# A change to a kernel

A Trainium2 kernel in Tile for eight cores. Each change is traced through the code before it is run; then its result is given, and at the end why.

## The inputs

From the reference program:

~~~python
kernel_name = 'mk_recurrent_d1_jaxref_r4_5c5fb3'
~~~

The reference program's inputs, by name, type and shape, before any split over the cores:

~~~text
L0_attn_x: bfloat16 [32, 512, 256]
L0_attn_x_proj_w: bfloat16 [64, 256]
L0_attn_dt_proj_w: bfloat16 [256, 32]
L0_attn_dt_proj_b: bfloat16 [256]
L0_attn_A_log: bfloat16 [256, 16]
L0_attn_D: bfloat16 [256]
L0_attn_x_proj_b_w: bfloat16 [64, 256]
L0_attn_dt_proj_b_w: bfloat16 [256, 32]
L0_attn_dt_proj_b_b: bfloat16 [256]
L0_attn_A_b_log: bfloat16 [256, 16]
L0_attn_D_b: bfloat16 [256]
L0_ffn_Wp1: bfloat16 [256, 128]
L0_ffn_bp1: bfloat16 [128]
L0_ffn_Wp2: bfloat16 [128, 8]
L0_ffn_bp2: bfloat16 [8]
L0_ffn_W1: bfloat16 [8, 256, 512]
L0_ffn_b1: bfloat16 [8, 512]
L0_ffn_W2: bfloat16 [8, 512, 256]
L0_ffn_b2: bfloat16 [8, 256]
L0_ffn_Wo: bfloat16 [256, 256]
L0_ffn_bo: bfloat16 [256]
~~~

## The kernel

This version passes the check below. Lines that stand in the diff are not repeated here, as marked.

~~~python
import concourse.bass as bass
import concourse.tile as tile
from concourse import mybir
from concourse.kernels.custom_comms.mesh import tile_mesh_allgather_device
F32 = mybir.dt.float32
BF = mybir.dt.bfloat16
ACTF = mybir.ActivationFunctionType
ALU = mybir.AluOpType
ET = mybir.EngineType
# ... lines 10 to 17 stand in the diff
    V, S, G, T, SY = nc.vector, nc.scalar, nc.gpsimd, nc.tensor, nc.sync
    from contextlib import ExitStack
    with ExitStack() as st:
# ... lines 21 to 194 stand in the diff
            lg = cst.tile([1, 4, 8], F32, name="lg")
# ... lines 196 to 205 stand in the diff
                b2 = cst.tile([128, 2], BF, name="b2_%d" % b)
                SY.dma_start(out=w1[:], in_=ins[Q + "W1"][bass.ds(e, 1), :, :].rearrange("e (h p) f -> p (e h) f", p=128))
                SY.dma_start(out=w2[:], in_=ins[Q + "W2"][bass.ds(e, 1), :, :].rearrange("e (h p) f -> p (e h) f", p=128))
                SY.dma_start(out=b1[:], in_=ins[Q + "b1"][bass.ds(e, 1), :].rearrange("e (h p) -> p (e h)", p=128))
# ... lines 210 to 354 stand in the diff
~~~

## The check

Each version is built for the chip and then run in the instruction-level simulator with its race detector on. The run must end, and the outputs must be finite and agree with the reference within bounds. A version can fail by a data race, a semaphore race, a deadlock, NaN or inf, wrong values, a read of memory that it has not written, or a refusal by the build. The simulator fills memory that was never written with NaN and refuses most reads of bytes that still belong to an earlier tile. Tile gives a tile its slot at its first write; tiles of one tag take their slots in the order in which the code first writes them, while other ready work may be reordered; a deadlock over slots is found when the kernel is built.

## Change 1, to the kernel above

~~~diff
--- before.py
+++ after.py
@@ -10,8 +10,16 @@
 NB, L, DI, NS, R = 4, 512, 256, 16, 32
 P = "L0_attn_"
 Q = "L0_ffn_"
+LA = 10
+SK = 6
 def input_shard_spec():
     return {"L0_attn_x": (("core_a", "core_b", "hbm"), None, None)}
+def is_b(g, k, s):
+    if g == 0 and k == 0 and s < 3:
+        return False
+    if g == 1 and k == 1 and s >= NS - 4:
+        return False
+    return s % 2 == 1
 def kernel(tc, ins, outs):
     nc = tc.nc
     x_in, out = ins[P + "x"], outs[0]
@@ -21,174 +29,221 @@
         cst = st.enter_context(tc.sbuf_pool(name="cst", bufs=1))
         big = st.enter_context(tc.sbuf_pool(name="big", bufs=2))
         wk = st.enter_context(tc.sbuf_pool(name="wk", bufs=2))
-        ap_ = st.enter_context(tc.sbuf_pool(name="ap", bufs=6))
-        hp = st.enter_context(tc.sbuf_pool(name="hp", bufs=4))
-        dgp = st.enter_context(tc.sbuf_pool(name="dgp", bufs=4))
+        ap_ = st.enter_context(tc.sbuf_pool(name="ap", bufs=LA))
+        hp = st.enter_context(tc.sbuf_pool(name="hp", bufs=6))
+        dgp = st.enter_context(tc.sbuf_pool(name="dgp", bufs=3))
+        drp = st.enter_context(tc.tile_pool(name="drp", bufs=1, space=bass.MemoryType.DRAM))
         bxp = st.enter_context(tc.psum_pool(name="bxp", bufs=2))
         yp = st.enter_context(tc.psum_pool(name="yp", bufs=1))
         mp = st.enter_context(tc.psum_pool(name="mp", bufs=2))
-        st.enter_context(tc.manual_schedule(engines={ET.PE, ET.Activation}))
+        st.enter_context(tc.manual_schedule(engines={ET.PE, ET.Activation, ET.DVE, ET.Pool}))
         def ps(shape, dt=F32):
             return mp.tile(shape, dt, name="m", tag="m")
-        xs = []
-        for g in range(2):
-            xg = big.tile([128, 8, DI], BF, name="xg")
-            for b in range(2):
-                SY.dma_start(out=xg[:, b * 4:b * 4 + 4, :], in_=x_in[g * 2 + b, :, :].rearrange("(j p) d -> p j d", p=128))
-            xs.append(xg)
-        pw = cst.tile([128, DI], BF, name="pw")
-        pbc = cst.tile([64, DI], BF, name="pbc")
-        for k, nm in enumerate(("x_proj_w", "x_proj_b_w")):
-            w = ins[P + nm]
-            S.dma_start(out=pw[k * 64:k * 64 + 32, :], in_=w[0:32, :])
-            S.dma_start(out=pw[k * 64 + 32:k * 64 + 64, :], in_=w[0:32, :])
-            S.dma_start(out=pbc[k * 32:k * 32 + 32, :], in_=w[32:64, :])
-        dtw = cst.tile([128, 2, 2, 2, R], BF, name="dtw")
+        xs = [cst.tile([128, 4, DI], BF, name="x%d" % b) for b in range(NB)]
+        def ldx(b):
+            SY.dma_start(out=xs[b][:], in_=x_in[b, :, :].rearrange("(j p) d -> p j d", p=128))
+        xl = cst.tile([4, DI], BF, name="xl")
+        pw = cst.tile([64, 2, DI], BF, name="pw")
+        dtw = cst.tile([128, 2, 2, R], BF, name="dtw")
         al = cst.tile([128, 2, 2, NS], BF, name="al")
         dsm = cst.tile([128, 2, 2, 2], BF, name="dsm")
-        for k, (a, b_, c, d_) in enumerate((("dt_proj_w", "A_log", "D", "dt_proj_b"), ("dt_proj_b_w", "A_b_log", "D_b", "dt_proj_b_b"))):
-            for dup in range(2):
-                S.dma_start(out=dtw[:, :, k, dup, :], in_=ins[P + a][:, :].rearrange("(h p) r -> p h r", p=128))
-            S.dma_start(out=al[:, :, k, :], in_=ins[P + b_][:, :].rearrange("(h p) r -> p h r", p=128))
-            S.dma_start(out=dsm[:, 0, k, :], in_=ins[P + c][:].rearrange("(h p) -> p h", p=128))
-            S.dma_start(out=dsm[:, 1, k, :], in_=ins[P + d_][:].rearrange("(h p) -> p h", p=128))
+        wp1 = cst.tile([128, 2, 128], BF, name="wp1")
+        wp2 = cst.tile([128, 8], BF, name="wp2")
+        bp1 = cst.tile([128, 1], BF, name="bp1")
+        bp2 = cst.tile([1, 8], BF, name="bp2")
+        wo = cst.tile([128, 2, DI], BF, name="wo")
+        bo = cst.tile([1, DI], BF, name="bo")
+        ldx(0)
+        S.dma_start(out=xl[:], in_=x_in[:, L - 1, :])
+        ldx(1)
+        S.dma_start(out=pw[:, 0, :], in_=ins[P + "x_proj_w"][:, :])
+        S.dma_start(out=pw[:, 1, :], in_=ins[P + "x_proj_b_w"][:, :])
+        SY.dma_start(out=wp1[:], in_=ins[Q + "Wp1"][:, :].rearrange("(h p) d -> p h d", p=128))
+        SY.dma_start(out=bp1[:], in_=ins[Q + "bp1"][:].unsqueeze(1))
+        names = (("dt_proj_w", "A_log", "D", "dt_proj_b"), ("dt_proj_b_w", "A_b_log", "D_b", "dt_proj_b_b"))
+        for k, (a, b_, c, d_) in enumerate(names):
+            SY.dma_start(out=dtw[:, :, k, :], in_=ins[P + a][:, :].rearrange("(h p) r -> p h r", p=128))
+            SY.dma_start(out=dsm[:, 1, k, :], in_=ins[P + d_][:].rearrange("(h p) -> p h", p=128))
+        SY.dma_start(out=wp2[:], in_=ins[Q + "Wp2"][:, :])
+        SY.dma_start(out=bp2[:], in_=ins[Q + "bp2"][:].unsqueeze(0))
+        for k, (a, b_, c, d_) in enumerate(names):
+            SY.dma_start(out=al[:, :, k, :], in_=ins[P + b_][:, :].rearrange("(h p) r -> p h r", p=128))
+            SY.dma_start(out=dsm[:, 0, k, :], in_=ins[P + c][:].rearrange("(h p) -> p h", p=128))
+        ldx(2)
+        ldx(3)
+        SY.dma_start(out=wo[:], in_=ins[Q + "Wo"][:, :].rearrange("(h p) d -> p h d", p=128))
+        SY.dma_start(out=bo[:], in_=ins[Q + "bo"][:].unsqueeze(0))
         ones = cst.tile([128, 128], BF, name="ones")
         ident = cst.tile([128, 128], BF, name="ident")
         identf = cst.tile([128, 128], F32, name="identf")
+        mhalf = cst.tile([128, 8], F32, name="mhalf")
+        mvx = cst.tile([128, 4, 5, 2], F32, name="mvx")
+        rsx = cst.tile([128, 4, 5], F32, name="rsx")
+        pre = cst.tile([128, 1], F32, name="pre")
         V.memset(ones[:], 1.0)
+        V.memset(mhalf[:], -0.5)
+        V.memset(mvx[:], 1.0)
+        S.activation(pre[:], mhalf[:, 0:1], ACTF.Gelu)
         G.affine_select(out=ident[:], in_=ones[:], pattern=[[1, 128]], compare_op=ALU.is_equal, fill=0.0, base=0, channel_multiplier=-1)
-        V.tensor_copy(identf[:], ident[:])
-        wo = cst.tile([128, 2, DI], BF, name="wo")
-        SY.dma_start(out=wo[:], in_=ins[Q + "Wo"][:, :].rearrange("(h p) d -> p h d", p=128))
-        bo = cst.tile([1, DI], BF, name="bo")
-        SY.dma_start(out=bo[:], in_=ins[Q + "bo"][:].unsqueeze(0))
-        wp1 = cst.tile([128, 2, 128], BF, name="wp1")
-        SY.dma_start(out=wp1[:], in_=ins[Q + "Wp1"][:, :].rearrange("(h p) d -> p h d", p=128))
-        wp2 = cst.tile([128, 8], BF, name="wp2")
-        SY.dma_start(out=wp2[:], in_=ins[Q + "Wp2"][:, :])
-        bp1 = cst.tile([128, 1], BF, name="bp1")
-        SY.dma_start(out=bp1[:], in_=ins[Q + "bp1"][:].unsqueeze(1))
-        bp2 = cst.tile([1, 8], BF, name="bp2")
-        SY.dma_start(out=bp2[:], in_=ins[Q + "bp2"][:].unsqueeze(0))
-        xl = cst.tile([4, DI], BF, name="xl")
-        SY.dma_start(out=xl[:], in_=x_in[:, L - 1, :])
-        eps = cst.tile([128, 1], F32, name="eps")
-        V.memset(eps[:], 1e-5)
+        G.tensor_copy(identf[:], ident[:])
+        def stat(xt, np_, mv):
+            bs = wk.tile([128, 6], F32, name="bs")
+            V.bn_stats(bs[:np_, :], xt)
+            V.bn_aggr(mv, bs[:np_, :])
+        def rstd(b, n):
+            v = wk.tile([128, 5], F32, name="ve")
+            V.tensor_scalar(v[:, 0:n], mvx[:, b, 0:n, 1], 1e-5, None, ALU.add)
+            G.tensor_tensor(rsx[:, b, 0:n], v[:, 0:n], mhalf[:, 0:n], ALU.pow)
+        xn = {}
+        def norm(b, j):
+            if j == 0:
+                xn[b] = wk.tile([128, 4, DI], BF, name="xn", tag="t2", bufs=3)
+            V.tensor_scalar(xn[b][:, j, :], xs[b][:, j, :], mvx[:, b, j, 0:1], rsx[:, b, j:j + 1], ALU.subtract, ALU.mult)
+        xnT = [cst.tile([128, 2, 1024], BF, name="xnT%d" % g) for g in range(2)]
+        def tpose(b, split):
+            g, o = b // 2, (b % 2) * 512
+            m = ps([128, 2, 4, 128], BF)
+            for h in range(2):
+                for j in range(4):
+                    T.transpose(m[:, h, j, :], xn[b][:, j, h * 128:h * 128 + 128], ident[:])
+            mm = m[:].rearrange("p h j t -> p h (j t)")
+            if split:
+                S.activation(xnT[g][:, 0, o:o + 512], mm[:, 0, :], ACTF.Copy)
+                V.tensor_copy(xnT[g][:, 1, o:o + 512], mm[:, 1, :])
+            else:
+                S.activation(xnT[g][:, :, o:o + 512], mm, ACTF.Copy)
+        pdT = cst.tile([128, 2, 64], BF, name="pdT")
+        pbT = cst.tile([128, 2, 64], BF, name="pbT")
+        dtwT = cst.tile([64, 2, 128], BF, name="dtwT")
+        Hh, Hl, BC = {}, {}, {}
+        BCs = [cst.tile([128, 8, 64], BF, name="BC%d" % g) for g in range(2)]
+        def hproj(b):
+            g, o = b // 2, (b % 2) * 512
+            m = ps([64, 512])
+            for h in range(2):
+                T.matmul(m[:], pdT[:, h, :], xnT[g][:, h, o:o + 512], start=(h == 0), stop=(h == 1))
+            Hh[b] = wk.tile([128, 512], BF, name="Hh", tag="t1", bufs=8)
+            Hl[b] = wk.tile([128, 512], BF, name="Hl", tag="t1", bufs=8)
+            S.activation(Hh[b][:64], m[:], ACTF.Copy)
+            V.tensor_tensor(Hl[b][:64], m[:], Hh[b][:64], ALU.subtract)
+        def bcproj(b, eng):
+            g = b // 2
+            m = ps([128, 4, 64])
+            for j in range(4):
+                jj = (b % 2) * 4 + j
+                for h in range(2):
+                    T.matmul(m[:, j, :], xnT[g][:, h, jj * 128:jj * 128 + 128], pbT[:, h, :], start=(h == 0), stop=(h == 1))
+            o = BCs[g][:, (b % 2) * 4:(b % 2) * 4 + 4, :]
+            if eng is V:
+                V.tensor_copy(o, m[:])
+            else:
+                S.activation(o, m[:], ACTF.Copy)
+        de = [[cst.tile([128, 2, 1024], F32, name="de%d%d" % (g, k)) for k in range(2)] for g in range(2)]
+        dsf = cst.tile([128, 2, 2, 2], F32, name="dsf")
+        def softplus(b, k, h):
+            g, o = b // 2, (b % 2) * 512
+            m = ps([128, 512])
+            q = slice(k * 32, k * 32 + 32)
+            T.matmul(m[:], dtwT[q, h, :], Hh[b][q, :], start=True, stop=False, tile_position=(k * 32, 0))
+            T.matmul(m[:], dtwT[q, h, :], Hl[b][q, :], start=False, stop=True, tile_position=(k * 32, 0))
+            S.activation(de[g][k][:, h, o:o + 512], m[:], ACTF.Softplus, bias=dsf[:, 1, k, h:h + 1])
+        uT = {}
+        def uts(g, k):
+            if (g, k) not in uT:
+                uT[g, k] = big.tile([128, 8, DI], BF, name="uT", bufs=3)
+            return uT[g, k]
+        def umul(eng, g, k, h, lo, n):
+            u = wk.tile([128, 1024], BF, name="u", tag="t2", bufs=3)
+            eng.tensor_tensor(u[:, 0:n], de[g][k][:, h, lo:lo + n], xnT[g][:, h, lo:lo + n], ALU.mult)
+            return u
+        def utr(u, eng, g, k, h, lo, n):
+            c = n // 128
+            m = ps([128, 8, 128], BF)
+            for j in range(c):
+                T.transpose(m[:, j, :], u[:, j * 128:j * 128 + 128], ident[:])
+            o = uts(g, k)[:, lo // 128:lo // 128 + c, h * 128:h * 128 + 128]
+            if eng is V:
+                V.tensor_copy(o, m[:, 0:c, :])
+            else:
+                S.activation(o, m[:, 0:c, :], ACTF.Copy)
+        CTd = [drp.tile([32, 1024], BF, name="CTd%d" % g) for g in range(2)]
+        def ctrows(g):
+            ct = wk.tile([128, 1024], BF, name="ct", tag="t2", bufs=3)
+            for b in range(2):
+                m = ps([32, 512])
+                for h in range(2):
+                    T.matmul(m[:], pbT[:, h, 32:64], xnT[g][:, h, b * 512:b * 512 + 512], start=(h == 0), stop=(h == 1))
+                S.activation(ct[:32, b * 512:b * 512 + 512], m[:], ACTF.Copy)
+                yield
+            SY.dma_start(out=CTd[g][:], in_=ct[:32])
+        stat(xs[0][:, 0, :], 128, mvx[:, 0, 0, :])
+        stat(xs[0][:, 1, :], 128, mvx[:, 0, 1, :])
+        stat(xl[:], 4, mvx[:4, 0, 4, :])
+        stat(xs[0][:, 2, :], 128, mvx[:, 0, 2, :])
+        stat(xs[0][:, 3, :], 128, mvx[:, 0, 3, :])
+        rstd(0, 5)
+        for j in range(4):
+            stat(xs[1][:, j, :], 128, mvx[:, 1, j, :])
+        rstd(1, 4)
+        m = ps([128, 2, 2, 64], BF)
+        for h in range(2):
+            for k in range(2):
+                T.transpose(m[:, h, k, :], pw[:, k, h * 128:h * 128 + 128], ident[:64, :64])
+        S.activation(pdT[:].rearrange("p h (k r) -> p h k r", k=2), m[:, :, :, 0:32], ACTF.Copy)
+        for h in range(2):
+            S.activation(pbT[:, h, :].rearrange("p (q k s) -> p k q s", q=2, k=2), m[:, h, :, 32:64].rearrange("p k (q s) -> p k q s", q=2), ACTF.Copy)
+        m = ps([64, 2, 128], BF)
+        for h in range(2):
+            T.transpose(m[:, h, :], dtw[:, h].rearrange("p k r -> p (k r)"), ident[:])
+        S.activation(dtwT[:], m[:], ACTF.Copy)
+        G.tensor_copy(dsf[:, 1], dsm[:, 1])
+        wp1f = cst.tile([128, 2, 128], F32, name="wp1f")
+        G.tensor_copy(wp1f[:], wp1[:])
+        bp1f = cst.tile([128, 1], F32, name="bp1f")
+        G.tensor_copy(bp1f[:], bp1[:])
+        for j in range(4):
+            norm(0, j)
+        xln = cst.tile([4, DI], F32, name="xln")
+        V.tensor_scalar(xln[:], xl[:], mvx[:4, 0, 4, 0:1], rsx[:4, 0, 4:5], ALU.subtract, ALU.mult)
+        tpose(0, True)
+        m = ps([128, 2, 4])
+        for h in range(2):
+            T.transpose(m[:, h, :], xln[:, h * 128:h * 128 + 128], identf[:4, :4])
+        xlT = cst.tile([128, 2, 4], F32, name="xlT")
+        V.tensor_copy(xlT[:], m[:])
+        for j in range(4):
+            norm(1, j)
+        hproj(0)
+        m = ps([128, 4])
+        for h in range(2):
+            T.matmul(m[:], wp1f[:, h, :], xlT[:, h, :], start=(h == 0), stop=(h == 1))
+        gl = cst.tile([128, 4], F32, name="gl")
+        S.activation(gl[:], m[:], ACTF.Gelu, bias=bp1f[:, 0:1])
+        tpose(1, True)
+        softplus(0, 0, 0)
+        hproj(1)
+        bcproj(0, V)
+        us = [umul(V, 0, 0, 0, 0, 512)]
+        softplus(1, 0, 0)
+        softplus(0, 0, 1)
+        softplus(1, 0, 1)
+        bcproj(1, V)
         aneg = cst.tile([128, 2, 2, NS], F32, name="aneg")
         S.activation(aneg[:], al[:], ACTF.Exp)
         V.tensor_scalar(aneg[:], aneg[:], -1.0, None, ALU.mult)
-        dsf = cst.tile([128, 2, 2, 2], F32, name="dsf")
-        V.tensor_copy(dsf[:], dsm[:])
-        dsum = cst.tile([128, 2], F32, name="dsum")
-        V.tensor_tensor(dsum[:], dsf[:, 0, 0, :], dsf[:, 0, 1, :], ALU.add)
-        diagd = cst.tile([128, 2, 128], BF, name="diagd")
-        for h in range(2):
-            V.tensor_scalar(diagd[:, h, :], ident[:], dsum[:, h:h + 1], None, ALU.mult)
-        pwT = cst.tile([128, 2, 128], BF, name="pwT")
-        pbT = cst.tile([128, 2, 64], BF, name="pbT")
-        m = ps([128, 2, 256], BF)
-        for h in range(2):
-            T.transpose(m[:, h, 0:128], pw[:, h * 128:h * 128 + 128], ident[:])
-            T.transpose(m[:, h, 128:192], pbc[:, h * 128:h * 128 + 128], ident[:64, :64])
-        V.tensor_copy(pwT[:], m[:, :, 0:128])
-        V.tensor_copy(pbT[:], m[:, :, 128:192])
-        dtwT = cst.tile([128, 2, 2, 128], BF, name="dtwT")
-        V.memset(dtwT[:], 0.0)
-        m = ps([128, 2, 128], BF)
-        for h in range(2):
-            T.transpose(m[:, h, :], dtw[:, h].rearrange("p a b r -> p (a b r)"), ident[:])
-        for k in range(2):
-            V.tensor_copy(dtwT[k * 64:k * 64 + 64, k], m[k * 64:k * 64 + 64])
-        bos = cst.tile([1, DI], BF, name="bos")
-        V.tensor_scalar(bos[:], bo[:], 0.3, None, ALU.mult)
-        def layernorm(xt, n, np_, odt, pool, nm):
-            mv = pool.tile([np_, n, 2], F32, name=nm + "mv")
-            for j in range(n):
-                bs = wk.tile([np_, 6], F32, name=nm + "bs")
-                V.bn_stats(bs[:], xt[:, j, :])
-                V.bn_aggr(mv[:, j, :], bs[:])
-            rs = pool.tile([np_, n], F32, name=nm + "rs")
-            S.activation(rs[:], mv[:, :, 1], ACTF.Ln, bias=eps[:np_, 0:1])
-            S.activation(rs[:], rs[:], ACTF.Exp, scale=-0.5)
-            xn = pool.tile([np_, n, DI], odt, name=nm + "xn", bufs=1)
-            for j in range(n):
-                V.tensor_scalar(xn[:, j, :], xt[:, j, :], mv[:, j, 0:1], rs[:, j:j + 1], ALU.subtract, ALU.mult)
-            return xn
-        state = [dict() for _ in range(2)]
-        def prep(g):
-            s_ = state[g]
-            xn = layernorm(xs[g], 8, 128, BF, wk, "g")
-            s_["xn"] = xn
-            yield
-            xnT = big.tile([128, 2, 1024], BF, name="xnT")
-            s_["xnT"] = xnT
-            for b in range(2):
-                m = ps([128, 2, 4, 128], BF)
-                for h in range(2):
-                    for j in range(4):
-                        T.transpose(m[:, h, j, :], xn[:, b * 4 + j, h * 128:h * 128 + 128], ident[:])
-                S.activation(xnT[:, :, b * 512:b * 512 + 512], m[:].rearrange("p h j t -> p h (j t)"), ACTF.Copy)
-                yield
-            H = wk.tile([128, 1024], BF, name="H")
-            for b in range(2):
-                m = ps([128, 512])
-                for h in range(2):
-                    T.matmul(m[:], pwT[:, h, :], xnT[:, h, b * 512:b * 512 + 512], start=(h == 0), stop=(h == 1))
-                S.activation(H[:, b * 512:b * 512 + 512], m[:], ACTF.Copy)
-                for k in range(2):
-                    q = slice(k * 64 + 32, k * 64 + 64)
-                    V.tensor_tensor(H[q, b * 512:b * 512 + 512], m[q, :], H[q, b * 512:b * 512 + 512], ALU.subtract)
-                yield
-            BC = big.tile([128, 8, 64], BF, name="BC")
-            s_["BC"] = BC
-            m = ps([128, 8, 64])
-            for j in range(8):
-                for h in range(2):
-                    T.matmul(m[:, j, :], xnT[:, h, j * 128:j * 128 + 128], pbT[:, h, :], start=(h == 0), stop=(h == 1))
-            S.activation(BC[:], m[:], ACTF.Copy)
-            yield
-            de = big.tile([128, 2, 2, 1024], F32, name="de")
-            s_["de"] = de
-            for k in range(2):
-                for h in range(2):
-                    for b in range(2):
-                        m = ps([128, 512])
-                        T.matmul(m[:], dtwT[:, k, h, :], H[:, b * 512:b * 512 + 512], start=True, stop=True)
-                        S.activation(de[:, k, h, b * 512:b * 512 + 512], m[:], ACTF.Softplus, bias=dsf[:, 1, k, h:h + 1])
-            yield
-            uT = big.tile([128, 2, 8, DI], BF, name="uT")
-            s_["uT"] = uT
-            for k in range(2):
-                for h in range(2):
-                    u = wk.tile([128, 1024], BF, name="u")
-                    G.tensor_tensor(u[:], de[:, k, h, :], xnT[:, h, :], ALU.mult)
-                    yield
-                    m = ps([128, 8, 128], BF)
-                    for j in range(8):
-                        T.transpose(m[:, j, :], u[:, j * 128:j * 128 + 128], ident[:])
-                    S.activation(uT[:, k, :, h * 128:h * 128 + 128], m[:], ACTF.Copy)
-                    yield
+        utr(us[0], V, 0, 0, 0, 0, 512)
+        u = umul(V, 0, 0, 0, 512, 512)
+        utr(u, V, 0, 0, 0, 512, 512)
         rt = {}
-        def router():
-            wp1f = cst.tile([128, 2, 128], F32, name="wp1f")
-            V.tensor_copy(wp1f[:], wp1[:])
+        def bg0():
+            u = umul(V, 0, 0, 1, 0, 512)
+            utr(u, V, 0, 0, 1, 0, 512)
+            u = umul(V, 0, 0, 1, 512, 512)
+            utr(u, V, 0, 0, 1, 512, 512)
             wp2f = cst.tile([128, 8], F32, name="wp2f")
             V.tensor_copy(wp2f[:], wp2[:])
-            bp1f = cst.tile([128, 1], F32, name="bp1f")
-            V.tensor_copy(bp1f[:], bp1[:])
             bp2f = cst.tile([1, 8], F32, name="bp2f")
             V.tensor_copy(bp2f[:], bp2[:])
-            xln = layernorm(xl[:].unsqueeze(1), 1, 4, F32, cst, "l")
-            m = ps([128, 2, 4])
-            for h in range(2):
-                T.transpose(m[:, h, :], xln[:, 0, h * 128:h * 128 + 128], identf[:4, :4])
-            xlT = cst.tile([128, 2, 4], F32, name="xlT")
-            V.tensor_copy(xlT[:], m[:])
-            m = ps([128, 4])
-            for h in range(2):
-                T.matmul(m[:], wp1f[:, h, :], xlT[:, h, :], start=(h == 0), stop=(h == 1))
-            gl = cst.tile([128, 4], F32, name="gl")
-            S.activation(gl[:], m[:], ACTF.Gelu, bias=bp1f[:, 0:1])
             m = ps([1, 4, 8])
             for b in range(NB):
                 T.matmul(m[:, b, :], gl[:, b:b + 1], wp2f[:], start=True, stop=True)
@@ -196,10 +251,23 @@
             V.tensor_tensor(lg[:], m[:], bp2f[:].unsqueeze(1).to_broadcast([1, 4, 8]), ALU.add)
             mx = cst.tile([1, 4, 8], F32, name="mx")
             ix = cst.tile([1, 4, 8], mybir.dt.uint32, name="ix")
+            for b in range(NB):
+                V.max_with_indices(mx[:, b, :], ix[:, b, :], lg[:, b, :])
+            rt["ix"] = ix
+            V.tensor_copy(dsf[:, 0], dsm[:, 0])
+            dsum = cst.tile([128, 2], F32, name="dsum")
+            V.tensor_tensor(dsum[:], dsf[:, 0, 0, :], dsf[:, 0, 1, :], ALU.add)
+            diagd = cst.tile([128, 2, 128], BF, name="diagd")
+            for h in range(2):
+                V.tensor_scalar(diagd[:, h, :], ident[:], dsum[:, h:h + 1], None, ALU.mult)
+            rt["diagd"] = diagd
+            bos = cst.tile([1, DI], BF, name="bos")
+            V.tensor_scalar(bos[:], bo[:], 0.3, None, ALU.mult)
+            rt["bos"] = bos
+        def wload():
             rt["W"] = []
             for b in range(NB):
-                V.max_with_indices(mx[:, b, :], ix[:, b, :], lg[:, b, :])
-                e = nc.sync.value_load(ix[0:1, b, 0:1], min_val=0, max_val=7)
+                e = nc.sync.value_load(rt["ix"][0:1, b, 0:1], min_val=0, max_val=7)
                 w1 = cst.tile([128, 2, 512], BF, name="w1_%d" % b)
                 w2 = cst.tile([128, 4, DI], BF, name="w2_%d" % b)
                 b1 = cst.tile([128, 4], BF, name="b1_%d" % b)
@@ -210,145 +278,269 @@
                 SY.dma_start(out=b2[:], in_=ins[Q + "b2"][bass.ds(e, 1), :].rearrange("e (h p) -> p (e h)", p=128))
                 b1f = cst.tile([128, 4], F32, name="b1f_%d" % b)
                 b2f = cst.tile([128, 2], F32, name="b2f_%d" % b)
+                rt["W"].append((w1, w2, b1f, b2f, b1, b2))
+        hold = [False]
+        gt = [cst.tile([128, 8, DI], BF, name="gt%d" % g) for g in range(2)]
+        def background():
+            yield from ctrows(0)
+            wload()
+            for b in (2, 3):
+                for j in range(4):
+                    stat(xs[b][:, j, :], 128, mvx[:, b, j, :])
+                    if j % 2:
+                        yield
+                rstd(b, 4)
+            yield
+            for b in (2, 3):
+                yield
+                for j in range(4):
+                    norm(b, j)
+                yield
+                yield
+                tpose(b, False)
+                yield
+                hproj_late(b)
+                yield
+            yield from spl()
+            for b in (2, 3):
+                bcproj(b, S)
+                yield
+            yield from ctrows(1)
+            for g, k in ((0, 1), (1, 0)):
+                yield from late_u(g, k)
+            yield from ffn()
+            while (0, 1) not in state_done:
+                yield
+            yield from late_u(1, 1)
+        Hlate = {}
+        def hproj_late(b):
+            hproj(b)
+        def spl():
+            hold[0] = True
+            todo = [(b, 1, h) for b in (0, 1) for h in range(2)] + [(b, k, h) for k in range(2) for b in (2, 3) for h in range(2)]
+            n = 0
+            for t in todo:
+                softplus(*t)
+                n += 1
+                if n % 2 == 0:
+                    yield
+            hold[0] = False
+        def late_u(g, k):
+            for h in range(2):
+                u = umul(G, g, k, h, 0, 1024)
+                yield
+                yield
+                utr(u, S, g, k, h, 0, 1024)
+                yield
+        def ffn():
+            for (w1, w2, b1f, b2f, b1, b2) in rt["W"]:
                 G.tensor_copy(b1f[:], b1[:])
                 G.tensor_scalar(b2f[:], b2[:], 0.3, 1.0, ALU.mult, ALU.mult)
-                rt["W"].append((w1, w2, b1f, b2f))
             yield
-        def ffn(g):
-            s_ = state[g]
-            xnT, xn = s_["xnT"], s_["xn"]
-            gt = big.tile([128, 8, DI], BF, name="gt", bufs=1)
-            s_["gt"] = gt
-            h1 = wk.tile([128, 2, 4, 512], BF, name="h1", bufs=1)
-            rr = wk.tile([128, 2, 2, 512], BF, name="rr", bufs=1)
-            th = wk.tile([128, 512], F32, name="th")
-            for b in range(2):
-                w1, w2, b1f, b2f = rt["W"][g * 2 + b]
+            hold[0] = True
+            for b in range(NB):
+                g, o = b // 2, (b % 2) * 512
+                w1, w2, b1f, b2f = rt["W"][b][:4]
+                h1 = wk.tile([128, 4, 512], BF, name="h1", bufs=1)
                 for f in range(4):
                     m = ps([128, 512])
                     for h in range(2):
-                        T.matmul(m[:], w1[:, h, f * 128:f * 128 + 128], xnT[:, h, b * 512:b * 512 + 512], start=(h == 0), stop=(h == 1))
-                    S.activation(h1[:, b, f, :], m[:], ACTF.Gelu, bias=b1f[:, f:f + 1])
-            yield
-            for b in range(2):
-                w1, w2, b1f, b2f = rt["W"][g * 2 + b]
+                        T.matmul(m[:], w1[:, h, f * 128:f * 128 + 128], xnT[g][:, h, o:o + 512], start=(h == 0), stop=(h == 1))
+                    S.activation(h1[:, f, :], m[:], ACTF.Gelu, bias=b1f[:, f:f + 1])
+                    if f % 2:
+                        yield
+                rr = wk.tile([128, 2, 512], BF, name="rr")
+                if b == NB - 1:
+                    hold[0] = False
                 for q in range(2):
                     m = ps([128, 512])
                     for f in range(4):
-                        T.matmul(m[:], w2[:, f, q * 128:q * 128 + 128], h1[:, b, f, :], start=(f == 0), stop=(f == 3))
-                    S.activation(rr[:, b, q, :], m[:], ACTF.Identity, scale=0.3, bias=b2f[:, q:q + 1])
+                        T.matmul(m[:], w2[:, f, q * 128:q * 128 + 128], h1[:, f, :], start=(f == 0), stop=(f == 3))
+                    S.activation(rr[:, q, :], m[:], ACTF.Identity, scale=0.3, bias=b2f[:, q:q + 1])
+                yield
+                for i in range(2):
+                    m = ps([128, 2, DI])
+                    for jj in range(2):
+                        j = i * 2 + jj
+                        for q in range(2):
+                            T.matmul(m[:, jj, :], rr[:, q, j * 128:j * 128 + 128], wo[:, q, :], start=(jj == 0 and q == 0), stop=False)
+                        T.matmul(m[:, jj, :], ones[0:1, :], rt["bos"][:], start=False, stop=False)
+                        for h in range(2):
+                            t0 = ((b % 2) * 4 + j) * 128
+                            T.matmul(m[:, jj, h * 128:h * 128 + 128], xnT[g][:, h, t0:t0 + 128], ident[:], start=False, stop=(jj == 1 and h == 1))
+                    mm = m[:].rearrange("p a d -> p (a d)")
+                    th = wk.tile([128, 512], BF, name="th", tag="t1", bufs=8)
+                    zb = wk.tile([128, 512], BF, name="zb", tag="t1", bufs=8)
+                    S.activation(th[:], mm, ACTF.Tanh, scale=0.5)
+                    S.activation(zb[:], mm, ACTF.Copy)
                     yield
-            for i in range(4):
-                b, j = i // 2, (i % 2) * 2
-                m = ps([128, 2, DI])
-                for jj in range(2):
-                    for q in range(2):
-                        T.matmul(m[:, jj, :], rr[:, b, q, (j + jj) * 128:(j + jj) * 128 + 128], wo[:, q, :], start=(jj == 0 and q == 0), stop=False)
-                    T.matmul(m[:, jj, :], ones[0:1, :], bos[:], start=False, stop=False)
-                    for h in range(2):
-                        t0 = (b * 4 + j + jj) * 128
-                        T.matmul(m[:, jj, h * 128:h * 128 + 128], xnT[:, h, t0:t0 + 128], ident[:], start=False, stop=(jj == 1 and h == 1))
-                th = wk.tile([128, 512], F32, name="th")
-                S.activation(th[:], m[:].rearrange("p a d -> p (a d)"), ACTF.Tanh, scale=0.5)
-                V.scalar_tensor_tensor(gt[:, i * 2:i * 2 + 2, :].rearrange("p a d -> p (a d)"), th[:], 1.0, m[:].rearrange("p a d -> p (a d)"), ALU.add, ALU.mult)
-                yield
-        def diags(g, k, s):
-            BC = state[g]["BC"]
+                    q_ = (b % 2) * 4 + i * 2
+                    go = gt[g][:, q_:q_ + 2, :].rearrange("p a d -> p (a d)")
+                    G.tensor_tensor(th[:], th[:], zb[:], ALU.mult)
+                    G.tensor_tensor(go, th[:], zb[:], ALU.add)
+                    yield
+        units = [(g, k, s, h) for g in range(2) for k in range(2) for s in range(NS) for h in range(2)]
+        n = len(units)
+        steps = [(i, (0, 1)) for i in range(n - SK)] + [(i, (b,)) for b in range(2) for i in range(n - SK, n)]
+        NSTEP = len(steps)
+        state_done = set()
+        a_t, bx_t, h_t, hT_t, pr_t, dg, cbt, ys = {}, {}, {}, {}, {}, {}, {}, {}
+        ep = [0]
+        def exp():
+            i = ep[0]
+            g, k, s, h = units[i]
+            a_t[i] = ap_.tile([128, 1024], BF, name="a")
+            S.activation(a_t[i][:], de[g][k][:, h, :], ACTF.Exp, scale=aneg[:, h, k, s:s + 1])
+            ep[0] += 1
+        def pump(i, most):
+            c = 0
+            while ep[0] < n and ep[0] <= i + 1:
+                exp()
+                c += 1
+            if hold[0]:
+                return
+            while ep[0] < n and ep[0] < i + LA and c < most:
+                exp()
+                c += 1
+        def dgs(i):
+            if i >= n or units[i][:3] in dg:
+                return
+            g, k, s = units[i][:3]
             o = []
             for q in range(2):
-                d = dgp.tile([128, 8, 128], BF, name="dg%d" % q)
-                c = k * 32 + q * 16 + s
-                G.affine_select(out=d[:], in_=BC[:, :, c:c + 1].to_broadcast([128, 8, 128]), pattern=[[0, 8], [1, 128]], compare_op=ALU.is_equal, fill=0.0, base=0, channel_multiplier=-1)
+                if q and is_b(g, k, s):
+                    cb = dgp.tile([128, 1024], BF, name="cb")
+                    SY.dma_start(out=cb[:], in_=CTd[g][k * 16 + s:k * 16 + s + 1, :].to_broadcast([128, 1024]))
+                    o.append(cb)
+                    continue
+                d = dgp.tile([128, 8, 128], BF, name="dg%d" % q, bufs=4 if q == 0 else 3)
+                c = q * 32 + k * 16 + s
+                G.affine_select(out=d[:], in_=BCs[g][:, :, c:c + 1].to_broadcast([128, 8, 128]), pattern=[[0, 8], [1, 128]], compare_op=ALU.is_equal, fill=0.0, base=0, channel_multiplier=-1)
                 o.append(d)
-            return o
-        def main(g, bg):
-            s_ = state[g]
-            de, uT, xnT = s_["de"], s_["uT"], s_["xnT"]
-            ys = [yp.tile([128, 2, DI], F32, name="y%d" % i) for i in range(4)]
-            for i in range(4):
+            dg[g, k, s] = o
+        def bx(si, b):
+            if si >= NSTEP:
+                return
+            i, bs = steps[si]
+            if b not in bs:
+                return
+            g, k, s, h = units[i]
+            m = bxp.tile([128, 512], F32, name="bx")
+            bx_t[i, b] = m
+            for j in range(4):
+                T.matmul(m[:, j * 128:j * 128 + 128], uT[g, k][:, b * 4 + j, h * 128:h * 128 + 128], dg[g, k, s][0][:, b * 4 + j, :], start=True, stop=True)
+        def scan(si, b):
+            i, bs = steps[si]
+            g, k, s, h = units[i]
+            if b == bs[0]:
+                h_t[si] = hp.tile([128, 1024], BF, name="h")
+            sl = slice(b * 512, b * 512 + 512)
+            o, a, x = h_t[si][:, sl], a_t[i][:, sl], bx_t[i, b][:]
+            if k:
+                o, a, x = o[:, ::-1], a[:, ::-1], x[:, ::-1]
+            V.tensor_tensor_scan(o, a, x, 0.0, ALU.mult, ALU.add)
+        def tr(si, b):
+            i, bs = steps[si]
+            if is_b(*units[i][:3]):
+                return
+            if b == bs[0]:
+                hT_t[si] = ps([128, 8, 128], BF)
+            for j in range(4):
+                jj = b * 4 + j
+                T.transpose(hT_t[si][:, jj, :], h_t[si][:, jj * 128:jj * 128 + 128], ident[:])
+        def post(si):
+            i, bs = steps[si]
+            g, k, s, h = units[i]
+            if is_b(g, k, s):
+                p = hp.tile([128, 1024], BF, name="pr", bufs=3)
+                G.tensor_tensor(p[:], h_t[si][:], dg[g, k, s][1][:], ALU.mult)
+                pr_t[si] = p
+            else:
+                lo, hi = bs[0] * 4, bs[-1] * 4 + 4
+                t = hp.tile([128, 8, 128], BF, name="hT", bufs=4)
+                S.activation(t[:, lo:hi, :], hT_t[si][:, lo:hi, :], ACTF.Copy)
+                hT_t[si] = t
+        def yinit(g, b):
+            for i in (2 * b, 2 * b + 1):
+                ys[g, i] = yp.tile([128, 2, DI], F32, name="y%d" % i)
                 for jj in range(2):
                     for h in range(2):
                         t0 = (i * 2 + jj) * 128
-                        T.matmul(ys[i][:, jj, h * 128:h * 128 + 128], xnT[:, h, t0:t0 + 128], diagd[:, h, :], start=(jj == 0 and h == 0), stop=False)
-            units = [(k, s, h) for k in range(2) for s in range(NS) for h in range(2)]
-            n = len(units)
-            a_t, bx_t, h_t, hT_t, dg = {}, {}, {}, {}, {}
-            def exp(i):
-                if i < n:
-                    k, s, h = units[i]
-                    a_t[i] = ap_.tile([128, 1024], F32, name="a")
-                    S.activation(a_t[i][:], de[:, k, h, :], ACTF.Exp, scale=aneg[:, h, k, s:s + 1])
-            def dgs(i):
-                if i < n and (units[i][0], units[i][1]) not in dg:
-                    dg[units[i][:2]] = diags(g, *units[i][:2])
-            def bx(i, b):
-                if i < n:
-                    k, s, h = units[i]
-                    m = bxp.tile([128, 512], F32, name="bx")
-                    bx_t[i, b] = m
-                    for j in range(4):
-                        T.matmul(m[:, j * 128:j * 128 + 128], uT[:, k, b * 4 + j, h * 128:h * 128 + 128], dg[k, s][0][:, b * 4 + j, :], start=True, stop=True)
-            def scan(i, b):
-                k, s, h = units[i]
-                if b == 0:
-                    h_t[i] = hp.tile([128, 1024], BF, name="h")
-                sl = slice(b * 512, b * 512 + 512)
-                o, a, x = h_t[i][:, sl], a_t[i][:, sl], bx_t[i, b][:]
-                if k:
-                    o, a, x = o[:, ::-1], a[:, ::-1], x[:, ::-1]
-                V.tensor_tensor_scan(o, a, x, 0.0, ALU.mult, ALU.add)
-            def tr(i, b):
-                if b == 0:
-                    hT_t[i] = ps([128, 8, 128], BF)
-                for j in range(4):
-                    jj = b * 4 + j
-                    T.transpose(hT_t[i][:, jj, :], h_t[i][:, jj * 128:jj * 128 + 128], ident[:])
-            def evac(i):
-                t = hp.tile([128, 8, 128], BF, name="hT")
-                S.activation(t[:], hT_t[i][:], ACTF.Copy)
-                hT_t[i] = t
-            def cm(i, b):
-                if i < 0:
-                    return
-                k, s, h = units[i]
-                for j in range(4):
-                    jj = b * 4 + j
-                    T.matmul(ys[jj // 2][:, jj % 2, h * 128:h * 128 + 128], dg[k, s][1][:, jj, :], hT_t[i][:, jj, :], start=False, stop=(i == n - 1 and jj % 2 == 1))
-            for q in range(4):
-                exp(q)
-                dgs(q)
-            bx(0, 0)
-            bx(0, 1)
-            for i in range(n):
-                dgs(i + 4)
-                exp(i + 4)
-                for b in range(2):
-                    scan(i, b)
-                for b in range(2):
-                    bx(i + 1, b)
-                    tr(i, b)
-                    cm(i - 1, b)
-                evac(i)
-                if i >= 2:
-                    next(bg, None)
-            cm(n - 1, 0)
-            cm(n - 1, 1)
-            for _ in bg:
-                pass
-            og = big.tile([128, 8, DI], BF, name="og", bufs=1)
-            for i in range(4):
-                tmp = wk.tile([128, 2, DI], F32, name="tmp")
-                V.scalar_tensor_tensor(tmp[:].rearrange("p a d -> p (a d)"), ys[i][:].rearrange("p a d -> p (a d)"), 0.5, s_["gt"][:, i * 2:i * 2 + 2, :].rearrange("p a d -> p (a d)"), ALU.mult, ALU.mult)
-                V.tensor_tensor(og[:, i * 2:i * 2 + 2, :], tmp[:], xs[g][:, i * 2:i * 2 + 2, :], ALU.add)
+                        T.matmul(ys[g, i][:, jj, h * 128:h * 128 + 128], xnT[g][:, h, t0:t0 + 128], rt["diagd"][:, h, :], start=(jj == 0 and h == 0), stop=False)
+        ufirst = {0: 0, 1: n // 2}
+        ulast = {0: n // 2 - 1, 1: n - 1}
+        def cm(si, b):
+            if si < 0:
+                return
+            i, bs = steps[si]
+            if b not in bs:
+                return
+            g, k, s, h = units[i]
+            if i == ufirst[g]:
+                yinit(g, b)
+            for j in range(4):
+                jj = b * 4 + j
+                o = ys[g, jj // 2][:, jj % 2, h * 128:h * 128 + 128]
+                stop = (i == ulast[g] and jj % 2 == 1)
+                if is_b(g, k, s):
+                    T.matmul(o, pr_t[si][:, jj * 128:jj * 128 + 128], ident[:], start=False, stop=stop)
+                else:
+                    T.matmul(o, dg[g, k, s][1][:, jj, :], hT_t[si][:, jj, :], start=False, stop=stop)
+        def final(g, i, eng):
+            b, j0 = g * 2 + i // 2, (i % 2) * 2
+            tmp = wk.tile([128, 512], F32, name="tmp")
+            V.scalar_tensor_tensor(tmp[:], ys[g, i][:].rearrange("p a d -> p (a d)"), 0.5, gt[g][:, i * 2:i * 2 + 2, :].rearrange("p a d -> p (a d)"), ALU.mult, ALU.mult)
+            og = wk.tile([128, 512], BF, name="og", tag="t1", bufs=8)
+            eng.tensor_tensor(og[:], tmp[:], xs[b][:, j0:j0 + 2, :].rearrange("p a d -> p (a d)"), ALU.add)
+            return og
+        def gather(g, i, og):
+            b, j0 = g * 2 + i // 2, (i % 2) * 2
+            ev = wk.tile([128, 8, 512], BF, name="ev")
+            tile_mesh_allgather_device(tc, ev[:], og[:], "R p f -> S p R f", replica_groups=[list(range(8))])
+            for hf in range(2):
+                SY.dma_start(out=out[:, :, :].rearrange("(r q) (j p) d -> q j p r d", q=4, p=128)[b, j0 + hf], in_=ev[:, :, hf * 256:hf * 256 + 256])
+        exp()
+        exp()
+        dgs(0)
+        dgs(2)
+        bx(0, 0)
+        bx(0, 1)
+        bg = background()
+        post_ops = {}
+        for si in range(NSTEP):
+            i, bs = steps[si]
+            dgs(i + 4)
+            pump(i, 2)
+            for b in bs:
+                scan(si, b)
+            if si == 0:
+                bg0()
+            for f in post_ops.pop(si, []):
+                f()
             for b in range(2):
-                ev = big.tile([128, 8, 1024], BF, name="ev", bufs=1)
-                tile_mesh_allgather_device(tc, ev[:], og[:, b * 4:b * 4 + 4, :].rearrange("p a d -> p (a d)"), "R p f -> S p R f", replica_groups=[list(range(8))])
-                for r in range(8):
-                    (SY if r % 2 else SY).dma_start(out=out[r * 4 + g * 2 + b, :, :].rearrange("(j p) d -> p j d", p=128), in_=ev[:, r, :].rearrange("p (j d) -> p j d", d=DI))
-        def chain(*gs):
-            for q in gs:
-                yield from q
-        for _ in prep(0):
-            pass
-        main(0, chain(router(), ffn(0), prep(1)))
-        main(1, chain(ffn(1)))
+                bx(si + 1, b)
+                if b in bs:
+                    tr(si, b)
+                cm(si - 2, b)
+            post(si)
+            if i == ulast[0]:
+                state_done.add((0, 1))
+                fin = {}
+                for q in range(4):
+                    post_ops.setdefault(si + 3, []).append(lambda q=q: fin.__setitem__(q, final(0, q, G)))
+                    post_ops.setdefault(si + 6 + 3 * q, []).append(lambda q=q: gather(0, q, fin[q]))
+            if len(bs) == 1 and i == n - 1 and bs[0] == 0:
+                fin1 = {}
+                for q in range(2):
+                    post_ops.setdefault(si + 3, []).append(lambda q=q: fin1.__setitem__(q, final(1, q, V)))
+                    post_ops.setdefault(si + 4 + q, []).append(lambda q=q: gather(1, q, fin1[q]))
+            if si >= 1:
+                next(bg, None)
+        for si in (NSTEP, NSTEP + 1):
+            for b in range(2):
+                cm(si - 2, b)
+        for f in [f for k in sorted(post_ops) for f in post_ops[k]]:
+            f()
+        fin2 = [final(1, q, V) for q in (2, 3)]
+        for q in (2, 3):
+            gather(1, q, fin2[q - 2])
~~~

### Trace

1. The diff, in order.
- Constants `LA = 10`, `SK = 6`, and `is_b(g, k, s)`, which picks the states that use a new path.
- Pools: `ap` 10 slots, `hp` 6, `dgp` 3, a DRAM pool `drp`. `manual_schedule` gains DVE and Pool.
- Inputs are reloaded per batch; `pw`, `dtw` and `dtwT` take new shapes.
- Layer norm becomes `stat`/`rstd`/`norm`, with `ALU.pow` on Pool.
- Projections, softplus and `u` become helpers over tags `m`, `t1` (8) and `t2` (3).
- `CTd[g]`, DRAM [32, 1024], is written by `ctrows(g)`.
- Prologue, `bg0`, `wload` and the generator `background()` replace `prep`, `router` and `chain`.
- The main loop becomes one step list over 128 units, with `dgs`, `bx`, `scan`, `tr`, `post`, `cm`, `final` and `gather`.

2. PSUM. `bxp` has 2 tiles of 512 fp32, one bank each; `yp` has y0..y3 at 2 KiB each; `mp` has 2. That is 2+4+2 = 8 banks. `ps([128, 8, 128], BF)` is 2048 bytes, one bank. The count is exact and fits.

3. SBUF bytes per partition, since the sum is near the limit.
- `cst`: x 8192, xnT 8192, de 32768, gt 8192, weights 4×4132 = 16528, BC 2048, and about 10210 for the rest, giving about 86130.
- `big`: 3×4096 = 12288.
- `wk`: t2 6144, t1 8192, h1 4096, rr 4096, tmp 4096, ev 16384, small 128, giving 43136.
- `ap`: 20480. `hp`: 12288+6144+8192 = 26624. `dgp`: 8192+6144+6144 = 20480.
- Total about 209138, plus a few hundred bytes of padding, against about 208 KiB. It fits by some 3 KiB. What the allgather helper allocates is not shown.

4. Operands. `G.tensor_tensor(..., ALU.pow)` reads `v` and `mhalf`, both SBUF, so Pool never touches PSUM there. In `utr` and `bcproj` the PSUM evacuations use V or S only. `umul(G, ...)` and the Pool products in `ffn` read SBUF. The two `Hh`/`Hl` matmuls in `softplus` use 32 rows at `k * 32` for both operands, matching `tile_position=(k * 32, 0)`. No illegal memory appears in these lines.

5. Prologue on tag `t2`, three slots: `xn[0]`, `xn[1]`, then `us[0]`. The second 512-column `u` needs `xn[0]` back. Its last readers are the `tpose(0, True)` transposes, earlier on PE and waiting on nothing behind that `u`. No cycle forms there. `m` tiles share two slots, and each evacuation sits on V or S ahead of anything that needs the later `m`.

6. First units. `dgs(0)` and `dgs(2)` cover s=0 and s=1, where `is_b` is False by `g == 0 and k == 0 and s < 3`. Both take the `affine_select` path. `bx(0, b)` reads `uT[0, 0]` columns 0:128, written by two `utr` calls before the loop. `bg0()` at si=0 writes columns 128:256 before `bx(1, b)`. `yinit` at si=2 finds `rt["diagd"]`, set in `bg0`. These are in order.

7. Question: is `CTd[0]` written before its first read? Reads come from `dgs`: `SY.dma_start(out=cb[:], in_=CTd[g][k * 16 + s:k * 16 + s + 1, :]...)` when `q and is_b(g, k, s)`. The loop calls `dgs(i + 4)` at the top of each step.
- si=0: unit 4 = (0,0,2,0), not is_b.
- si=1: unit 5, same key, returns.
- si=2: unit 6 = (0,0,3,0); s=3 is odd and not below 3, so is_b is True. The read of row 3 is emitted here.

8. The writer is `SY.dma_start(out=CTd[g][:], in_=ct[:32])`, the last line of `ctrows`, reached only after both loop `yield`s. `bg = background()` runs nothing, and `next(bg, None)` is called under `if si >= 1`, at the end of a step.
- si=1: `ctrows(0)` b=0, yield.
- si=2: b=1, yield.
- si=3: the DMA into `CTd[0]`.
So the read is traced at the top of si=2 and the only write at the end of si=3. Tile builds dependencies from program order, so the read has no earlier writer to wait for; the write can only be ordered after it. `CTd` is touched by nothing else. The row read is memory never written.

9. The value is used: `post(6)` multiplies `h_t[6]` by `dg[0, 0, 3][1]`, and `cm` puts the product into y. So the read is not dead.

10. Remaining places: `uT[0, 1]`. Count background yields: ctrows 1–2, stats 3–6, one at 7, batches 2 and 3 at 8–17, `spl` 12 tasks in pairs 18–23, `bcproj` 24–25, `ctrows(1)` 26–27. `late_u(0, 1)` has its h=0 product at 28 and its `utr` at 30; h=1 has its product at 31 and its `utr` at 33. Unit 33 (h=1) is read by `bx(33, b)` at si=32. That is a second read ahead of its write, columns 128:256. For h=0, `bx(32)` at si=31 follows the `utr` at 30 and is ordered.

11. `CTd[1]` is written at next 28, while its first reader, unit 66, is issued at si=62: ordered. `state_done` is set at si=63, ahead of `late_u(1, 1)`'s gate.

12. Weighing. The earliest and certain fault is the row 3 read of `CTd[0]`, one step ahead of its only write on every schedule; the `uT[0, 1]` read follows later. Both are reads of unwritten bytes. The NaN fill could make it surface as NaN, and a builder check could refuse it, but the forecast is a read of memory that was never written.

Verdict before the run: it reads memory that it has not written, or goes out of bounds (chance of passing: 4 in 100).

### Result

The version produced NaN or inf.

~~~text
concourse.bass_interp.WorkerFailure: Worker process crashed during simulation: 1 (exit code 1), 2 (exit code 1), 3 (exit code 1), 4 (exit code 1), 5 (exit code 1), 6 (exit code 1), 7 (exit code 1), 8 (exit code 1)
Worker 1 raised bass_rust.NonfiniteError: CTd0_186 has 131072 nan elements, 100%
(The other workers' errors are in this exception's `raised`, and on stderr.)
~~~

## Trying a fix

Steps 7 and 8 found this: `CTd0_186` is `CTd[0]`, and 131072 is 128 x 1024, one whole broadcast `cb` load of unwritten DRAM. The repair traces `ctrows(0)` before si=2; taking it out of `background()` also brings step 10's late `uT[0, 1]` write forward.

~~~diff
--- before.py
+++ after.py
@@ -265,4 +265,6 @@
             V.tensor_scalar(bos[:], bo[:], 0.3, None, ALU.mult)
             rt["bos"] = bos
+            for _ in ctrows(0):
+                pass
         def wload():
             rt["W"] = []
@@ -283,5 +285,4 @@
         gt = [cst.tile([128, 8, DI], BF, name="gt%d" % g) for g in range(2)]
         def background():
-            yield from ctrows(0)
             wload()
             for b in (2, 3):
~~~

`bg0()` writes `CTd[0]` at si=0, ahead of the first read at si=2. Two yields leave `background()`, so the h=1 `utr` of `uT[0, 1]` moves from next 33 to 31, before `bx` reads it at si=32. The order of `t2` tiles is unchanged, and no storage is added. A second fault in the late collectives, the split tail or the accuracy of the bf16 path could still show; that is the main risk. Chance of passing: 70 in 100.

The patched version passed the check.

The patched version passed: no read of unwritten `CTd[0]` remains, and the patch cures that order. No run tested the `uT[0, 1]` shift alone, and the patched version was not run on a chip. It gives up the spread of `ctrows(0)` over the first steps: its matmuls and copies now stand in `bg0()`, ahead of `bx(1, b)`. The `cb` path keeps every state that the change gave it.

## Why change 1 failed

Tile builds dependencies from the order in which the code issues accesses, so a read issued before the only write of its buffer has no writer to wait for. Before the change nothing read through `CTd`: `diags` built both operands from `BC`, and `for _ in prep(0)` ran to its end before `main(0, ...)`. The same rule decides `uT[0, 1]`: the `utr` that fills a column range must be issued before the `bx` that reads it.

On a chip the printed code shows harm (not run): row 3 would bring whatever the DRAM held, `post` multiplies it into `pr`, and `cm` adds that to y, so outputs would be wrong.

The trace in hindsight. The forecast named the right fault and the right buffer, but the check reported it as NaN or inf, not as a read of memory that was never written. Steps 7 and 8 decided the fault and hold. Step 12 missed only the form of the report, in its last clause. It had foreseen that "The NaN fill could make it surface as NaN", which the message shows. Step 3 rested on the unprinted allgather helper; since the simulation started, the build found room.

The second fault, in step 10, recounts correctly: `utr` for h=1 at call 33, `bx(33, b)` at si=32. The run stopped on `CTd0`, so that fault was never seen in a run. The patched version does not have it: with the two yields of `ctrows(0)` gone from `background()`, that `utr` falls at call 31, ahead of si=32, by a margin of one step.

To carry over. When a change moves a producer into a generator that is advanced once per loop step while consumers are issued some units ahead, count the `next` call that reaches each write and compare it with the step that issues the first read, for every buffer so filled.
